# A change to a kernel

A Trainium2 kernel in raw Bass. Each change is traced through the code before it is run; then its result is given, and at the end why.

## The inputs

From the reference program:

~~~python
kernel_name = 'mk_macaron_d1_jaxref_r8_58b2b0'
~~~

The reference program's inputs, by name, type and shape:

~~~text
L0_attn_x: float32 [32, 256, 128]
L0_attn_Wq: float32 [128, 128]
L0_attn_bq: float32 [128]
L0_attn_Wk: float32 [128, 128]
L0_attn_bk: float32 [128]
L0_attn_Wv: float32 [128, 128]
L0_attn_bv: float32 [128]
L0_attn_gamma: float32 [128]
L0_attn_beta: float32 [128]
L0_ffn_k0: bool [256, 512]
L0_ffn_k1: bool [512, 512]
L0_ffn_k2: bool [512, 128]
L0_ffn_s0: float32 []
L0_ffn_s1: float32 []
L0_ffn_s2: float32 []
~~~

## The kernel

This version passes the check below. Parts that the changes do not touch are left out, as marked.

~~~python
import numpy as np
from contextlib import ExitStack
import concourse.bass as bass
from concourse import mybir
from concourse.alu_op_type import AluOpType as ALU
F32 = mybir.dt.float32
F16 = mybir.dt.float16
U8 = mybir.dt.uint8
ACT = mybir.ActivationFunctionType
AX = mybir.AxisListType
RMAX = bass.bass_isa.ReduceOp.max
P = 128
SEQ = 256
TILE = 512
TT = TILE // P
HEADS, HD = 16, 8
GROUPS, LANES = 4, 4
ROWS = 32
# ... lines 19 to 22 left out
UNITS = 32
PAIRS = UNITS // 2
HALF = 16
HB = 8
MAXES = HB // 2
HIDDEN = 512
KC = HIDDEN // P
EPS = 1e-5
XN_SCALE = 2.0 ** 8
W0_UNIT = 0.5
W1_UNIT = 2.0 ** -8
Q_MAX = 2.0 ** 13
M_UNIT = 2.0 ** -14
FFN_OUT = 0.5 * 2 * 2 / (XN_SCALE * W0_UNIT / 2 * W1_UNIT)
# ... lines 37 to 52 stand in the diff
Z_USES = 10
Q_SPREADS = PARTS + 1
SPREADS = Q_SPREADS + PARTS
SPREADS_FIRST = 4
PROBS = 6
# ... lines 58 to 70 stand in the diff
        self.t, self.par, self.cur, self.prev, self.prep = t, par, cur, prev, prep
        self.ffn_a, self.ffn_b = ffn_a, ffn_b
        self.pace = pace
        self.next_a, self.next_b = next_a, next_b
        self.own_contexts = own_contexts
        self.stats_a = cur and ffn_a is not None
        names = [n for n, _ in MISC if
                 (n in PREP_USES and prep) or (n in ("CT0", "CT1") and prev)]
        self.misc = {n: misc_base + i for i, n in enumerate(names)}
def macaron_layer(nc, x, wq, bq, wk, bk, wv, bv, gamma, beta, k0, k1, k2, s0, s1, s2, out):
    tokens = x.shape[0] * x.shape[1]
    TILES = tokens // TILE
    x_flat = x.rearrange("n s d -> (n s d)")
    out_flat = out.rearrange("n s d -> (n s d)")
    with ExitStack() as ctx:
        def sb(name, shape, dt=F32):
            return ctx.enter_context(nc.sbuf_tensor(name, shape, dt))
        def bank(name):
            return ctx.enter_context(nc.psum_tensor(name, [P, TILE], F32))
        def sem(name):
            return ctx.enter_context(nc.semaphore(name))
        ident = sb("ident", [P, P])
# ... lines 93 to 97 left out
        w0 = sb("w0", [P, HIDDEN], F16)
        w0_diff = sb("w0_diff", [P, HIDDEN], F16)
        w1 = sb("w1", [P, KC, HIDDEN], F16)
        w2 = sb("w2", [P, KC, P], F16)
# ... lines 102 to 106 left out
        ffn_scale = sb("ffn_scale", [P, 1])
# ... lines 108 to 123 left out
        gamma_b = sb("gamma_b", [P, P])
        beta_b = sb("beta_b", [P, P])
        bv_b = sb("bv_b", [P, P])
        minus_half = sb("minus_half", [P, TT])
        plus_half = sb("plus_half", [P, 3])
        eps = sb("eps", [P, TT])
        x0 = sb("x0", [P, TT, P])
        x1 = [sb(f"x1_{i}", [P, TT, P]) for i in range(2)]
        x2 = [sb(f"x2_{i}", [P, TT, P]) for i in range(2)]
        x3 = sb("x3", [P, TT, P])
        ffn_bn = sb("ffn_bn", [P, TT, 6])
        ffn_mv = sb("ffn_mv", [P, TT, 2])
        ffn_xc = sb("ffn_xc", [P, TT, P])
# ... lines 137 to 142 stand in the diff
        att_mv = sb("att_mv", [P, TT, 2])
        att_xc = sb("att_xc", [P, TT, P])
        att_ve = sb("att_ve", [P, TT])
        att_rs = sb("att_rs", [P, TT])
        att_xn = [sb(f"att_xn{i}", [P, TT, P]) for i in range(2)]
# ... lines 148 to 151 left out
        q_rows = [sb(f"q_rows{i}", [P, GROUPS, TILE], F16) for i in range(2)]
        k_rows = [sb(f"k_rows{i}", [P, GROUPS, TILE], F16) for i in range(2)]
# ... lines 154 to 160 left out
        probs = [sb(f"probs{i}", [P, LANES, TILE]) for i in range(PROBS)]
        ctx_t = sb("ctx_t", [P, GROUPS, SEQ])
        den = sb("den", [P, 2, HEADS])
        ctx_n = sb("ctx_n", [P, 2, P])
        att_y = sb("att_y", [P, 2, P])
        tail_bn = sb("tail_bn", [P, 2, 6])
        tail_mv = sb("tail_mv", [P, 2, 2])
        tail_xc = sb("tail_xc", [P, 2, P])
        tail_ve = sb("tail_ve", [P, 2])
        tail_rs = sb("tail_rs", [P, 2])
        tail_n = sb("tail_n", [P, 2, P])
        tail_g = sb("tail_g", [P, 2, P])
        xn_bv = [sb(f"xn_bv{i}", [P, TT, P]) for i in range(2)]
        x1_beta = [sb(f"x1_beta{i}", [P, TT, P]) for i in range(2)]
        ps_z = [bank(f"ps_z{i}") for i in range(2)]
        ps_s = ctx.enter_context(nc.psum_tensor("ps_s", [P, 2, TILE], F32))
# ... lines 177 to 182 stand in the diff
        s_tile1 = sem("tile1_loaded")
        s_x0 = sem("x0_loaded")
        s_out = sem("out_stored")
        s_const = sem("consts_made")
        s_vfill = [sem(f"v_cols{i}_filled") for i in range(2)]
        s_kfill = [sem(f"k_rows{i}_filled") for i in range(2)]
        s_setd = sem("setup_vector")
        s_setp = sem("setup_pool")
        s_wt = sem("wt_transposed")
        s_wthi = sem("wt_hi_made")
        s_w1 = sem("w1_made")
        f_bn, f_mv, f_rs, f_xn = sem("ffn_bn_done"), sem("ffn_mv_done"), sem("ffn_rstd_steps"), sem("ffn_xn_done")
        z_full, z_hi, z_free = sem("z_full"), sem("z_hi_made"), sem("z_free")
        a_bn, a_mv, a_rs, a_xn = sem("att_bn_done"), sem("att_mv_done"), sem("att_rstd_steps"), sem("att_xn_done")
        m_full, m_hi, m_free = sem("misc_full"), sem("misc_hi_made"), sem("misc_free")
        mt_full, mt_free = sem("max_transposed"), sem("max_copied")
        s_spread = sem("rows_spread")
        s_full, s_max = sem("scores_full"), sem("max_done")
        s_mscaled = sem("max_scaled")
        s_mparts = sem("max_parts_made")
        s_mrows = sem("max_rows_placed")
        t_full, s_exp = sem("shifted_scores_full"), sem("exp_done")
        c_full, c_free = sem("context_full"), sem("context_copied")
        s_den = sem("den_inverted")
        s_y = sem("att_y_done")
        t_bn, t_mv, t_rs = sem("tail_bn_done"), sem("tail_mv_done"), sem("tail_rstd_steps")
# ... lines 209 to 214 stand in the diff
        def second_ffn(tile):
            return 2 * tile + 5 if tile <= T - 5 else T + tile
        def full(t, r):
            return Iteration(t, r, ffn_a=second_ffn(t - 2), ffn_b=first_ffn(t + 2),
                             next_b=first_ffn(t + 3) if t + 3 < T else None, misc_base=6 * t + 2)
        head = [Iteration(0, 0, prev=False, ffn_b=2, next_b=3, misc_base=4, pace=PACE_ZERO),
# ... lines 221 to 232 stand in the diff
                steps(it)
            for t in range(LOOP_FROM, LOOP_TO):
                steps(full(t, t % 2))
            for it in tail:
                steps(it)
        CONST_IDENT, CONST_NORM = 4, 10
        SETD_W0, SETD_FFN, SETD_SQUARES, SETD_BOUND, SETD_FIT, SETD_ALL = 7, 11, 13, 15, 19, 24
# ... lines 240 to 257 stand in the diff
            return AT_STATS_B if it.prev else AT_STATS_B_ZERO
        def at_stats_prep(it):
            return AT_STATS_PREP if it.prev else AT_STATS_PREP_ZERO
        def ffn_work(it, s):
            if it.pace:
                f = it.ffn_b if it.ffn_a is None else it.ffn_a
                return [(f, it.ffn_b is None, it.pace[s])] if s in it.pace else []
            if 0 <= s < HALF and it.ffn_b is not None:
                return [(it.ffn_b, False, s)]
            if s >= HALF and it.ffn_a is not None:
# ... lines 268 to 283 stand in the diff
            return it.t - 1, 1 - it.par, when.get(s, ()) if it.prev else ()
        def pair_of(p):
            return p // (PAIRS // 2), p // 2 % GROUPS, 2 * (p % 2)
        def softmax_lane(p):
            return 2 - 2 * (p % 2)
# ... lines 289 to 293 left out
        def _(sp):
            def start_of(t):
                return t * (TILE * P) if isinstance(t, int) else sp.snap(t * (TILE * P))
            def tile_rows(flat, start):
                return flat[bass.ds(start, TILE * P)].rearrange("(b p a d) -> p b a d", b=2, p=P, a=2)
            def load_x(start):
                sp.dma_start(x0[:].rearrange("p (b a) d -> p b a d", b=2), tile_rows(x_flat, start)).then_inc(s_x0, 16)
            def store_x3(start):
                sp.dma_start(tile_rows(out_flat, start), x3[:].rearrange("p (b a) d -> p b a d", b=2)).then_inc(s_out, 16)
            def spread(par, lo, hi):
                for n in range(lo, hi):
                    if n < Q_SPREADS:
                        src = (qk_hi[0], qk_hi[0], qk_lo[0], no_max)[n]
# ... lines 307 to 311 left out
            def place_max(t, par, hb):
                sp.wait_ge(mt_free, 4 * t + hb + 1)
                b, g0 = hb // 2, 2 * (hb % 2)
                sp.dma_start(q_rows[par][PARTS::ROWS // 2, g0:g0 + 2, b * SEQ:(b + 1) * SEQ],
                             max_rows[:]).then_inc(s_mrows, 16)
# ... lines 317 to 334 left out
            def steps(it):
# ... lines 336 to 344 left out
                if not it.prev:
                    sp.wait_ge(m_free, it.misc["K"] + 1)
                    spread(1 - par, 0, SPREADS)
                    place_max(t, par, 0)
                if it.next_b is not None:
                    start = start_of(t + 3)
                    sp.wait_ge(z_free, Z_USES * (it.ffn_b + 1))
                    load_x(start)
                if it.prep and it.prev:
                    sp.wait_ge(m_free, it.misc["K"] + 1)
                    sp.wait_ge(t_full, PAIRS * t + 1)
                    spread(1 - par, 0, SPREADS_FIRST)
                if it.cur:
                    place_max(t, par, 1)
                if it.prep and it.prev:
# ... lines 360 to 372 stand in the diff
            g = nc.gpsimd
            g.memset(ident[:], 0.0).then_inc(s_const, 1)
# ... lines 375 to 379 left out
            g.memset(minus_half[:], -0.5).then_inc(s_const, 1)
            g.memset(plus_half[:], 0.5).then_inc(s_const, 1)
            g.memset(eps[:], EPS).then_inc(s_const, 1)
# ... lines 383 to 385 left out
            for j in range(LANES):
                last = g.tensor_copy(lane_order[:].rearrange("p (j i x e) -> p j i x e", j=LANES, x=2, e=2)[:, j],
                                     ident[:].rearrange("p (x j e i) -> p j i x e", x=2, j=LANES, e=2)[:, j])
            last.then_inc(s_const, 1)
            g.memset(k_rows[0][:], -1.0 / M_UNIT).then_inc(s_kfill[0], 1)
            def normalize(dst, src, mv, xc, ve, rs, n, steps_done, k, done):
                shape = [P, n, P]
                g.tensor_tensor(ve[:], mv[:, :, 1], eps[:, 0:n], ALU.add).then_inc(steps_done, 1)
                g.tensor_tensor(xc[:], src, mv[:, :, 0:1].broadcast_to(shape), ALU.subtract)
                pool.wait_ge(steps_done, k + 1)
# ... lines 396 to 401 stand in the diff
                normalize(ffn_xn[:], src[:], ffn_mv, ffn_xc, ffn_ve, ffn_rs, TT, f_rs, 2 * f, f_xn)
            def att_norm(t, par):
                pool.wait_ge(a_mv, t + 1)
                normalize(att_xn[par][:], x1[par][:], att_mv, att_xc, att_ve, att_rs, TT, a_rs, 2 * t, a_xn)
            def split_max(t, hb):
                n = 4 * t + hb
                pool.wait_ge(s_max, MAXES * (n + 1))
                at_least(pool, mt_full, n)
                g.tensor_tensor(max_scaled[:], row_max[hb % 2][:], max_unit[:], ALU.mult)
                g.tensor_tensor(max_parts[:, :, 0, :], row_max[hb % 2][:], max_unit[:], ALU.mult).then_inc(s_mscaled, 1)
                pool.wait_ge(s_mscaled, n + 1)
                g.tensor_tensor(max_parts[:, :, 1, :], max_scaled[:], max_parts[:, :, 0, :],
                                ALU.subtract).then_inc(s_mparts, 1)
            def tail_y(t, b, par, use):
                pool.wait_ge(s_base, t + 1)
                pool.wait_ge(m_free, use + 1)
                g.tensor_tensor(att_y[:], ctx_n[:], xn_bv[par][:, 2 * b:2 * b + 2, :], ALU.add).then_inc(s_y, 1)
            def tail_norm(t, b, par):
                n = 2 * t + b
                pool.wait_ge(t_mv, n + 1)
                normalize(tail_n[:], att_y[:], tail_mv, tail_xc, tail_ve, tail_rs, 2, t_rs, 2 * n, t_n)
                pool.wait_ge(t_n, 2 * n + 1)
                g.tensor_tensor(tail_g[:], tail_n[:], gamma_b[:].unsqueeze(1).broadcast_to([P, 2, P]),
                                ALU.mult).then_inc(t_n, 1)
                pool.wait_ge(t_n, 2 * n + 2)
                g.tensor_tensor(x2[par][:, 2 * b:2 * b + 2, :], tail_g[:], x1_beta[par][:, 2 * b:2 * b + 2, :],
                                ALU.add).then_inc(s_x2, 1)
# ... lines 429 to 446 left out
            def steps(it):
# ... lines 448 to 463 left out
                if it.prev:
                    tail_y(t - 1, 0, 1 - par, it.misc["CT0"])
                    tail_norm(t - 1, 0, 1 - par)
                if it.cur:
                    split_max(t, 1)
                    if not it.own_contexts:
# ... lines 470 to 484 stand in the diff
                return ps_z[use % 2]
            def ffn_transpose(f):
                at_least(pe, z_free, Z_USES * f - 1)
                pe.wait_ge(f_xn, f + 1)
                for i in range(TT):
                    last = pe.transpose(bank_of(0)[:, i * P:(i + 1) * P], ffn_xn[:, i, :], ident[:])
                last.then_inc(z_full, 1)
            def ffn_in(f, m):
                pe.wait_ge(z_free, Z_USES * f + 1 + max(0, m - 1))
                o = bank_of(1 + m)
                pe.matmul(o[:], w0[:, m * P:(m + 1) * P], ffn_hi[:, 0, :], start=True, stop=False)
                pe.matmul(o[:], w0[:, m * P:(m + 1) * P], ffn_lo[:, 0, :], start=False, stop=True).then_inc(z_full, 1)
            def ffn_mid(f, n):
                m, k = n // KC, n % KC
                o = bank_of(5 + m)
                pe.wait_ge(z_free, Z_USES * f + max(2 + k, 4 + m))
                w = w1[:, k, m * P:(m + 1) * P]
                pe.matmul(o[:], w, ffn_hi[:, 1 + k, :], start=(k == 0), stop=False)
                last = pe.matmul(o[:], w, ffn_lo[:, 1 + k, :], start=False, stop=(k == KC - 1))
                if k == KC - 1:
                    last.then_inc(z_full, 1)
            def ffn_out(f, i, k):
                o = bank_of(9)[:, i * P:(i + 1) * P]
                if i == 0:
                    pe.wait_ge(z_free, Z_USES * f + max(6 + k, 8))
                pe.matmul(o, ffn_hi[:, 5 + k, i * P:(i + 1) * P], w2[:, k, :], start=(i == 0 and k == 0),
                          stop=False)
                last = pe.matmul(o, ffn_lo[:, 5 + k, i * P:(i + 1) * P], w2[:, k, :], start=False,
                                 stop=(i == TT - 1 and k == KC - 1))
                if i == TT - 1 and k == KC - 1:
                    last.then_inc(z_full, 1)
            def ffn_piece(f, s):
                if s == 0:
                    ffn_transpose(f)
                elif s in FFN_IN:
                    ffn_in(f, FFN_IN[s])
                for at, lo, hi in FFN_MID:
                    if s == at:
                        for n in range(lo, hi):
                            ffn_mid(f, n)
# ... lines 525 to 530 stand in the diff
                at_least(pe, mt_free, last_max["m"])
                uses_done[0] = use + 1
            def att_transpose(t, par, use):
                misc_wait(use)
                pe.wait_ge(a_xn, t + 1)
                for i in range(TT):
                    last = pe.transpose(ps_m[:, i * P:(i + 1) * P], att_xn[par][:, i, :], ident[:])
                last.then_inc(m_full, 1)
            def project(w, use):
                misc_wait(use)
                n = 0
                for ww in (wt_hi, wt_lo):
                    for xx in (att_hi, att_lo):
                        last = pe.matmul(ps_m[:], ww[:, w, :], xx[:], start=(n == 0), stop=(n == 3))
                        n += 1
                last.then_inc(m_full, 1)
            def project_v(use):
                misc_wait(use)
                for i in range(TT):
                    n = 0
                    for xx in (att_hi, att_lo):
                        for ww in (wt_hi, wt_lo):
                            last = pe.matmul(ps_m[:, i * P:(i + 1) * P], xx[:, i * P:(i + 1) * P], ww[:, 2, :],
# ... lines 554 to 596 left out
            def context(t, par, grp):
                b, g = grp // GROUPS, grp % GROUPS
                n = 2 * GROUPS * t + grp
                pe.wait_ge(s_exp, 2 * n + 2)
                if g % 2 == 0:
                    at_least(pe, c_free, pairs_done[0])
                    at_least(pe, mt_free, last_max["c"])
                for a in range(2):
                    v = v_cols[par][:, 2 * b + a].rearrange("p h c -> p (h c)")
                    for j in range(LANES):
                        col = V_COLS * (2 * LANES * (g // 2) + 2 * j + g % 2) - CTX_ROWS * (g % 2)
                        last = pe.matmul(ps_c[ROWS * j:ROWS * (j + 1), 0:SEQ], v[:, col:col + ROWS],
                                         probs[n % PROBS][:, j, a * SEQ:(a + 1) * SEQ],
                                         start=(a == 0 and g % 2 == 0), stop=(a == 1 and g % 2 == 1))
                last.then_inc(c_full, 1)
                pairs_done[0] = GROUPS * t + (grp + 1) // 2
            def context_transpose(t, b, use):
                misc_wait(use)
                pe.wait_ge(c_free, GROUPS * t + 2 * (b + 1))
                for a in range(2):
                    for pair in range(2):
                        c = (2 * a + pair) * P
                        last = pe.transpose(ps_m[:, c:c + P], ctx_t[:, 2 * b + pair, a * P:(a + 1) * P], ident[:])
                last.then_inc(m_full, 1)
            def max_transpose(t, hb):
                if hb % 2:
                    at_least(pe, m_free, uses_done[0])
                    o = ps_m
                else:
                    at_least(pe, c_free, pairs_done[0])
                    o = ps_c
                at_least(pe, mt_free, 4 * t + hb)
                pe.wait_ge(s_mparts, 4 * t + hb + 1)
                for a in range(2):
                    last = pe.transpose(o[:].bitcast(F16)[0:4 * LANES, 2 * SEQ + a * P:2 * SEQ + (a + 1) * P],
                                        max_parts[:, a * LANES:(a + 1) * LANES].rearrange("p j c g -> p (j c g)"),
                                        ident16[:])
                last.then_inc(mt_full, 1)
                last_max["m" if hb % 2 else "c"] = 4 * t + hb + 1
# ... lines 636 to 666 left out
            def steps(it):
                t, par = it.t, it.par
                for s in range(UNITS):
# ... lines 670 to 688 left out
                    if it.prep:
# ... lines 690 to 692 left out
                            project(0, it.misc["Q"])
                        if s == at(it, "K"):
                            project(1, it.misc["K"])
# ... lines 696 to 703 stand in the diff
            def z_split(f, use):
                act.wait_ge(z_full, Z_USES * f + use + 1)
                a_.activation(ffn_hi[:, use, :], ps_z[use % 2][:], ACT.Relu if use else ACT.Copy,
                              scale=1.0 if use else XN_SCALE).then_inc(z_hi, 1)
            def ffn_piece(f, s):
                if s == 0:
                    z_split(f, 0)
                elif s in FFN_IN:
# ... lines 712 to 717 stand in the diff
            def qk_split(w, use):
                act.wait_ge(m_full, use + 1)
                a_.activation(qk_hi[w][:], ps_m[:], ACT.Identity, bias=b_fit[:, w:w + 1]).then_inc(m_hi, 1)
            def v_copy(t, par, use):
                act.wait_ge(m_full, use + 1)
                at_least(act, c_full, 2 * GROUPS * (t - 1))
# ... lines 724 to 737 stand in the diff
                at_least(act, s_mrows, 16 * (4 * t + hb))
                o = ps_m if hb % 2 else ps_c
                a_.activation(max_rows[:], o[:].bitcast(F16)[0:4 * LANES, 2 * SEQ:3 * SEQ], ACT.Copy).then_inc(mt_free, 1)
            def context_copy(t, grp):
                if grp % 2:
                    act.wait_ge(c_full, 2 * GROUPS * t + grp + 1)
                    a_.activation(ctx_t[:, grp // 2, :], ps_c[:, 0:SEQ], ACT.Copy).then_inc(c_free, 1)
            ffn_piece(0, 0)
            act.wait_ge(s_setd, SETD_W0)
            a_.activation(w1[:], k1_raw[:], ACT.Identity, bias=w1_scale[:, 1:2], scale=w1_scale[:, 0:1]).then_inc(s_w1, 1)
            for s in range(1, 16):
                ffn_piece(0, s)
                if s == AT_WT_HI:
                    act.wait_ge(s_wt, 1)
                    a_.activation(wt_hi[:].rearrange("p i n -> p (i n)"), ps_c[:, 0:3 * P], ACT.Copy).then_inc(s_wthi, 1)
# ... lines 753 to 772 left out
            def steps(it):
                t, par = it.t, it.par
                for s in range(UNITS):
# ... lines 776 to 779 left out
                    tile, _, pairs = softmax_pairs(it, s)
# ... lines 781 to 786 left out
                    tile, _, groups = contexts(it, s)
# ... lines 788 to 792 left out
                    if it.prep:
# ... lines 794 to 796 left out
                            qk_split(0, it.misc["Q"])
                        if s == at(it, "K"):
                            qk_split(1, it.misc["K"])
# ... lines 800 to 807 stand in the diff
            done = [0]
            def step(ins):
                done[0] += 1
                ins.then_inc(s_setd, 1)
# ... lines 812 to 873 left out
            def mean_var(bn, mv, n, mv_done):
                for i in range(n):
                    last = v.bn_aggr(mv[:, i, :], bn[:, i, :])
                last.then_inc(mv_done, 1)
            def ffn_stats(src):
                stats(src, ffn_bn, TT, f_bn)
            def ffn_mean_var(f):
                mean_var(ffn_bn, ffn_mv, TT, f_mv)
            def ffn_mean_var_wait(f):
                at_least(dve, f_xn, f)
                dve.wait_ge(f_bn, f + 1)
            def z_rest(f, use):
# ... lines 886 to 889 left out
                else:
                    v.scalar_tensor_tensor(out=ffn_lo[:, 0, :], in0=ps_z[0][:], scalar=XN_SCALE,
                                           in1=ffn_hi[:, 0, :], op0=ALU.mult, op1=ALU.subtract).then_inc(z_free, 1)
            def ffn_residual(f, src, dst, stored=None, based=None):
                dve.wait_ge(z_full, Z_USES * f + Z_USES)
                if based is not None:
                    dve.wait_ge(s_base, based)
                if stored is not None:
                    at_least(dve, s_out, 16 * stored)
                v.scalar_tensor_tensor(out=dst[:].rearrange("p t d -> p (t d)"), in0=ps_z[1][:],
                                       scalar=ffn_scale[:, 0:1], in1=src[:].rearrange("p t d -> p (t d)"),
                                       op0=ALU.mult, op1=ALU.add).then_inc(z_free, 1)
            def ffn_piece(f, s, src, dst, stored=None, based=None):
                if s == 0:
                    z_rest(f, 0)
                elif s in FFN_IN:
                    z_rest(f, 1 + FFN_IN[s])
                elif s in FFN_MID_DONE:
# ... lines 908 to 913 stand in the diff
            def att_mean_var_wait(t):
                at_least(dve, a_xn, t)
                dve.wait_ge(a_bn, t + 1)
            def att_rest(t):
                dve.wait_ge(m_hi, 3 * t + 1)
                v.scalar_tensor_tensor(out=att_lo[:], in0=ps_m[:], scalar=XN_SCALE, in1=att_hi[:],
                                       op0=ALU.mult, op1=ALU.subtract).then_inc(m_free, 1)
            def qk_rest(t, w):
                dve.wait_ge(m_hi, 3 * t + 2 + w)
                v.scalar_tensor_tensor(out=qk_lo[w][:], in0=ps_m[:], scalar=b_fit[:, w:w + 1], in1=qk_hi[w][:],
                                       op0=ALU.add, op1=ALU.subtract).then_inc(m_free, 1)
            def row_maxima(t, p):
                b, g, j = pair_of(p)
                hb = p // (HB // 2)
                dve.wait_ge(s_full, PAIRS * t + p + 1)
# ... lines 929 to 934 left out
            def context_den(t, b, use):
                dve.wait_ge(m_full, use + 1)
                v.reciprocal(den[:], contexts_by_head()[:, :, :, HD]).then_inc(s_den, 1)
            def context_norm(t, b):
                dve.wait_ge(s_den, 2 * t + b + 1)
                at_least(dve, s_y, 2 * t + b)
                v.tensor_tensor(ctx_n[:].rearrange("p a (h i) -> p a h i", i=HD), contexts_by_head()[:, :, :, 0:HD],
                                den[:].unsqueeze(3).broadcast_to([P, 2, HEADS, HD]), ALU.mult).then_inc(m_free, 1)
            def tail_stats(t, b):
                dve.wait_ge(s_y, 2 * t + b + 1)
                stats(att_y, tail_bn, 2, t_bn)
# ... lines 946 to 985 left out
            ffn_stats(x0)
            ffn_mean_var_wait(2)
            ffn_mean_var(2)
            def steps(it):
# ... lines 990 to 1002 stand in the diff
                    if norm_b:
# ... lines 1004 to 1011 stand in the diff
                        ffn_residual(second_ffn(t - 3), x2[1 - par], x3, stored=t - 3)
                    pieces = ffn_work(it, s - 1)
                    maxima_first = any(piece in FFN_MID_DONE for _, _, piece in pieces)
                    if maxima_first and it.cur and s % 2 == 0:
# ... lines 1016 to 1023 left out
                    if norm_prep:
                        mean_var(att_bn, att_mv, TT, a_mv)
                    if norm_b:
# ... lines 1027 to 1034 stand in the diff
                        if it.prev and s - 1 == at(it, f"CT{b}"):
                            context_den(t - 1, b, it.misc[f"CT{b}"])
                    if it.prev:
# ... lines 1038 to 1051 left out
                    if it.next_b is not None and s == stats_b[0]:
                        dve.wait_ge(s_x0, 16 * (t + 3))
                        ffn_stats(x0)
# ... lines 1055 to 1066 stand in the diff
    import concourse.bacc as bacc
    from concourse.bass_utils import run_bass_kernel_spmd
    nc = bacc.Bacc("TRN2", target_bir_lowering=False, num_devices=1)
# ... lines 1070 to 1081 left out
~~~

## The check

Each version is built for the chip and then run in the instruction-level simulator with its race detector on. The run must end, and the outputs must be finite and agree with the reference within bounds. A version can fail by a data race, a semaphore race, a deadlock, NaN or inf, wrong values, a read of memory that it has not written, or a refusal by the build. The simulator fills memory that was never written with NaN and refuses most reads of bytes that still belong to an earlier tile. The race detector takes semaphore waits and drains, with what follows from them, as order. Queue order serves between TensorE's matmuls and transposes, except in the row-tile case below; on another engine it does not order a compute instruction's write after an earlier compute instruction's read, whatever the distance. It also counts as data races, when nothing orders them, two engines on one PSUM bank and 32-partition quadrant, reads included; two matmuls from different row tiles of one tiling mode into one bank and quadrant; and two Pool instructions in which different Q7 cores both read or both write the same 16 partitions, the cores being counted from each operand's start partition. A wait on an engine's compute instruction covers its earlier compute instructions. Most reads of SBUF or PSUM bytes last written under another tensor's name are refused, padding included.

## Change 1, to the kernel above

~~~diff
--- before.py
+++ after.py
@@ -37,16 +37,13 @@
 PIECES = 16
 PACE_ZERO = {5 + piece: piece for piece in range(PIECES)}
 PACE_ALONE = {8 + piece * 23 // 15: piece for piece in range(PIECES)}
-PACE_LAST = {3 + piece: piece for piece in range(PIECES)}
 MISC = [("CT0", 7), ("LNT", 9), ("Q", 12), ("K", 14), ("CT1", 23), ("V", 29)]
 AT = dict(MISC)
 AT_ZERO = {"LNT": 2, "Q": 4, "K": 6, "V": 8}
 AT_OWN_LAST = {"CT0": 7, "CT1": 19}
-AT_LAST = {"CT0": 3, "CT1": 9}
 AT_CONTEXT = {0: (0, 1), 3: (2,), 4: (3,), 16: (4, 5), 19: (6,), 20: (7,)}
 AT_CONTEXT_EARLY = {0: (0, 1), 3: (2,), 5: (3,), 7: (4,), 8: (5,), 13: (6,), 16: (7,)}
 AT_CONTEXT_OWN = (21, 25, 29)
-AT_CONTEXT_LAST = (0, 3, 5, 7, 8)
 AT_MAX = (10, 19, 26, 3)
 AT_MAX_EARLY = (10, 17, 25, 2)
 PREP_USES = ("LNT", "Q", "K", "V")
@@ -58,13 +55,17 @@
 WARM_UP = 16
 AT_STATS_A, AT_STATS_B, AT_STATS_PREP = (3, 6), (23, 27), (19, 26)
 AT_STATS_A_ALONE, AT_STATS_B_ZERO, AT_STATS_PREP_ZERO = (3, 4), (28, 29), (25, 31)
-AT_STATS_NEXT_A, AT_STATS_NEXT_A_LAST = 27, 15
-AT_STATS_TAIL, AT_STATS_TAIL_EARLY, AT_STATS_TAIL_LAST = (11, 28), (11, 22), (8, 11)
+AT_STATS_SOLO = (27, 28)
+AT_STATS_TAIL, AT_STATS_TAIL_EARLY = (11, 28), (11, 22)
 FFN_IN = {2: 0, 3: 1, 4: 2, 5: 3}
 FFN_MID = tuple((6 + n, 2 * n, 2 * n + 2) for n in range(8))
 FFN_MID_DONE = {7: 0, 9: 1, 11: 2, 13: 3}
 FFN_OUT_AT = {14: (0, 1), 15: (2, 3)}
 FFN_RESIDUAL = 15
+SOLO_BANKS = (("z0", "z1", "z0", "z1", "z0", "s0", "s1", "t0", "t1", "z1"),
+              ("z0", "c", "m", "z0", "c", "s0", "s1", "t0", "t1", "z1"),)
+SOLO_IN_WAITS = ((1, 1, 2, 3), (1, 1, 1, 2),)
+SOLO_BEFORE_LAST, SOLO_LAST = 0, 1
 class Iteration:
     def __init__(self, t, par, cur=True, prev=True, prep=True, ffn_a=None, ffn_b=None,
                  next_a=None, next_b=None, misc_base=None, pace=None, own_contexts=False):
@@ -137,6 +138,10 @@
         ffn_ve = sb("ffn_ve", [P, TT])
         ffn_rs = sb("ffn_rs", [P, TT])
         ffn_xn = sb("ffn_xn", [P, TT, P])
+        solo_bn = sb("solo_bn", [P, TT, 6])
+        solo_mv = sb("solo_mv", [P, TT, 2])
+        solo_ve = sb("solo_ve", [P, TT])
+        solo_rs = sb("solo_rs", [P, TT])
         ffn_hi = sb("ffn_hi", [P, 9, TILE], F16)
         ffn_lo = sb("ffn_lo", [P, 9, TILE], F16)
         att_bn = sb("att_bn", [P, TT, 6])
@@ -177,6 +182,8 @@
         ps_t = ctx.enter_context(nc.psum_tensor("ps_t", [P, 2, TILE], F32))
         ps_c = bank("ps_c")
         ps_m = bank("ps_m")
+        solo_banks = {"z0": ps_z[0][:], "z1": ps_z[1][:], "s0": ps_s[:, 0, :], "s1": ps_s[:, 1, :],
+                      "t0": ps_t[:, 0, :], "t1": ps_t[:, 1, :], "c": ps_c[:], "m": ps_m[:]}
         s_ffn_in = sem("ffn_params_loaded")
         s_proj_in = sem("projections_loaded")
         s_norm_in = sem("gamma_beta_bv_loaded")
@@ -209,6 +216,11 @@
         t_n = sem("tail_steps")
         s_x2 = sem("x2_done")
         s_base = sem("tail_base_done")
+        q_mv, q_rs, q_xn = sem("solo_mv_done"), sem("solo_rstd_steps"), sem("solo_xn_done")
+        q_full = [sem(f"solo{n}_full") for n in range(len(SOLO_BANKS))]
+        q_hi = [sem(f"solo{n}_hi_made") for n in range(len(SOLO_BANKS))]
+        q_lo = [sem(f"solo{n}_lo_made") for n in range(len(SOLO_BANKS))]
+        s_vec = sem("vector_norm_steps")
         T = TILES
         def first_ffn(tile):
             return tile if tile <= 3 else 2 * tile - 4
@@ -221,12 +233,10 @@
                 Iteration(1, 1, ffn_b=3, next_b=4, misc_base=8)]
         LOOP_FROM, LOOP_TO = 2, TILES - 2
         tail = [Iteration(T - 2, 0, ffn_a=second_ffn(T - 4), misc_base=6 * (T - 2) + 2, pace=PACE_ALONE),
-                Iteration(T - 1, 1, prep=False, ffn_a=second_ffn(T - 3), next_a=second_ffn(T - 2),
-                          misc_base=6 * (T - 1) + 2, pace=PACE_ALONE, own_contexts=True),
-                Iteration(T, 0, cur=False, prep=False, ffn_a=second_ffn(T - 2),
-                          next_a=second_ffn(T - 1), misc_base=6 * (T - 1) + 4, pace=PACE_LAST)]
-        LAST_FFN = second_ffn(T - 1)
-        assert LAST_FFN == 2 * T - 1
+                Iteration(T - 1, 1, prep=False, ffn_a=second_ffn(T - 3), misc_base=6 * (T - 1) + 2,
+                          pace=PACE_ALONE, own_contexts=True)]
+        L, L_PAR, L_USE = T - 1, (T - 1) % 2, 6 * (T - 1) + 4
+        FFN_OF_L3 = second_ffn(T - 3)
         assert (LOOP_TO - LOOP_FROM) % 2 == 0 and LOOP_FROM % 2 == 0
         def run(eng, steps):
             for it in head:
@@ -240,18 +250,15 @@
         AT_WT, AT_WT_HI, AT_WT_LO = 11, 12, 13
         FIRST = {3: "LNT", 4: "Q", 5: "K", 6: "V"}
         def at(it, name):
-            if not it.cur:
-                return AT_LAST[name]
             if it.own_contexts:
                 return AT_OWN_LAST[name]
             return (AT if it.prev else AT_ZERO)[name]
         def at_max(it):
             return AT_MAX_EARLY if it.own_contexts else AT_MAX
         def at_max_last(it):
-            return at_max(it)[3] if it.cur else 1
+            return at_max(it)[3]
         def at_tails(it):
-            return (AT_STATS_TAIL_LAST if not it.cur else AT_STATS_TAIL_EARLY if it.own_contexts
-                    else AT_STATS_TAIL)
+            return AT_STATS_TAIL_EARLY if it.own_contexts else AT_STATS_TAIL
         def at_stats_a(it):
             return AT_STATS_A_ALONE if it.pace else AT_STATS_A
         def at_stats_b(it):
@@ -268,16 +275,12 @@
                 return [(it.ffn_a, True, s - HALF)]
             return []
         def softmax_pairs(it, s):
-            if not it.cur:
-                return it.t - 1, 1 - it.par, (HALF // 2 + s,) if s < HALF // 2 else ()
             if s % 2:
                 return it.t, it.par, ()
             if s < HALF:
                 return it.t - 1, 1 - it.par, ((s + HALF) // 2,) if it.prev else ()
             return it.t, it.par, ((s - HALF) // 2,)
         def contexts(it, s):
-            if not it.cur:
-                return it.t - 1, 1 - it.par, (AT_CONTEXT_LAST.index(s) + 3,) if s in AT_CONTEXT_LAST else ()
             if it.own_contexts and s in AT_CONTEXT_OWN:
                 return it.t, it.par, (AT_CONTEXT_OWN.index(s),)
             when = AT_CONTEXT_EARLY if it.own_contexts else AT_CONTEXT
@@ -360,13 +363,14 @@
                     spread(1 - par, SPREADS_FIRST, SPREADS)
                 if it.cur:
                     place_max(t, par, 2)
-                if not it.cur:
-                    start = start_of(t - 2)
-                    sp.wait_ge(z_free, Z_USES * (it.ffn_a + 1))
-                    store_x3(start)
             run(sp, steps)
-            sp.wait_ge(z_free, Z_USES * (LAST_FFN + 1))
-            store_x3(start_of(TILES - 1))
+            sp.wait_ge(z_free, Z_USES * (FFN_OF_L3 + 1))
+            store_x3(start_of(T - 3))
+            place_max(L, L_PAR, 3)
+            sp.wait_ge(q_lo[SOLO_BEFORE_LAST], Z_USES)
+            store_x3(start_of(T - 2))
+            sp.wait_ge(q_lo[SOLO_LAST], Z_USES)
+            store_x3(start_of(T - 1))
             sp.wait_ge(s_out, 16 * TILES)
         @block.gpsimd
         def _(pool):
@@ -396,6 +400,13 @@
                 g.tensor_tensor(rs[:], ve[:], minus_half[:, 0:n], ALU.pow).then_inc(steps_done, 1)
                 pool.wait_ge(steps_done, k + 2)
                 g.tensor_tensor(dst, xc[:], rs[:].unsqueeze(2).broadcast_to(shape), ALU.mult).then_inc(done, 1)
+            def inverse_deviation(rs, ve, mv, n, steps_done, k):
+                g.tensor_tensor(ve[:], mv[:, :, 1], eps[:, 0:n], ALU.add).then_inc(steps_done, 1)
+                pool.wait_ge(steps_done, k + 1)
+                g.tensor_tensor(rs[:], ve[:], minus_half[:, 0:n], ALU.pow).then_inc(steps_done, 1)
+            def solo_deviation(n):
+                pool.wait_ge(q_mv, n + 1)
+                inverse_deviation(solo_rs, solo_ve, solo_mv, TT, q_rs, 2 * n)
             def ffn_norm(f, src):
                 at_least(pool, z_full, Z_USES * f - (Z_USES - 1))
                 pool.wait_ge(f_mv, f + 1)
@@ -470,15 +481,21 @@
                         split_max(t, 2)
                 if it.prev:
                     tail_y(t - 1, 1, 1 - par, it.misc["CT1"])
+                if it.own_contexts:
+                    split_max(t, 2)
                 if it.next_b is not None:
                     ffn_norm(it.next_b, x0)
                 if it.prev:
                     tail_norm(t - 1, 1, 1 - par)
                 if it.own_contexts:
-                    split_max(t, 2)
-                if it.next_a is not None:
-                    ffn_norm(it.next_a, x2[1 - par])
+                    solo_deviation(SOLO_BEFORE_LAST)
             run(pool, steps)
+            split_max(L, 3)
+            tail_y(L, 0, L_PAR, L_USE)
+            tail_norm(L, 0, L_PAR)
+            pool.wait_ge(t_mv, 2 * L + 2)
+            inverse_deviation(tail_rs, tail_ve, tail_mv, 2, t_rs, 4 * L + 2)
+            solo_deviation(SOLO_LAST)
         @block.tensor
         def _(pe):
             def bank_of(use):
@@ -525,6 +542,34 @@
                 for k in FFN_OUT_AT.get(s, ()):
                     for i in range(TT):
                         ffn_out(f, i, k)
+            def solo_bank(n, use):
+                return solo_banks[SOLO_BANKS[n][use]]
+            def solo_transpose(n):
+                pe.wait_ge(q_xn, n + 1)
+                for i in range(TT):
+                    last = pe.transpose(solo_bank(n, 0)[:, i * P:(i + 1) * P], ffn_xn[:, i, :], ident[:])
+                last.then_inc(q_full[n], 1)
+            def solo_in(n, m):
+                pe.wait_ge(q_lo[n], SOLO_IN_WAITS[n][m])
+                w, o = w0[:, m * P:(m + 1) * P], solo_bank(n, 1 + m)
+                pe.matmul(o, w, ffn_hi[:, 0, :], start=True, stop=False)
+                pe.matmul(o, w, ffn_lo[:, 0, :], start=False, stop=True).then_inc(q_full[n], 1)
+            def solo_mid(n, k, m):
+                pe.wait_ge(q_lo[n], 2 + k)
+                w, o = w1[:, k, m * P:(m + 1) * P], solo_bank(n, 5 + m)
+                pe.matmul(o, w, ffn_hi[:, 1 + k, :], start=(k == 0), stop=False)
+                last = pe.matmul(o, w, ffn_lo[:, 1 + k, :], start=False, stop=(k == KC - 1))
+                if k == KC - 1:
+                    last.then_inc(q_full[n], 1)
+            def solo_out(n, k):
+                pe.wait_ge(q_lo[n], 6 + k)
+                for i in range(TT):
+                    o = solo_bank(n, 9)[:, i * P:(i + 1) * P]
+                    pe.matmul(o, ffn_hi[:, 5 + k, i * P:(i + 1) * P], w2[:, k, :], start=(i == 0 and k == 0), stop=False)
+                    last = pe.matmul(o, ffn_lo[:, 5 + k, i * P:(i + 1) * P], w2[:, k, :], start=False,
+                                     stop=(i == TT - 1 and k == KC - 1))
+                if k == KC - 1:
+                    last.then_inc(q_full[n], 1)
             pairs_done, uses_done, last_max = [0], [0], {"c": 0, "m": 0}
             def misc_wait(use):
                 at_least(pe, m_free, use)
@@ -696,8 +741,67 @@
                         if s == at(it, "V"):
                             project_v(it.misc["V"])
             run(pe, steps)
-            for s in range(16):
-                ffn_piece(LAST_FFN, s)
+            def last_shifted(s):
+                p = HALF // 2 + s
+                if p % (HB // 2) == 0:
+                    pe.wait_ge(s_mrows, 16 * (4 * L + p // (HB // 2) + 1))
+                if s == 1:
+                    pe.wait_ge(s_max, PAIRS * (L + 1))
+                else:
+                    pe.wait_ge(s_exp, PAIRS * L + (p if s == 0 else p - 1))
+                b, g, _ = pair_of(p)
+                for a in range(2):
+                    for i in range(2):
+                        r = slice(ROWS * (softmax_lane(p) + i), ROWS * (softmax_lane(p) + i + 1))
+                        c = b * SEQ + a * P
+                        last = pe.matmul((ps_s if s % 2 else ps_t)[:, i, a * SEQ:(a + 1) * SEQ], k_rows[L_PAR][r, g, c:c + P],
+                                         q_rows[L_PAR][r, g, b * SEQ:(b + 1) * SEQ], start=True, stop=True)
+                last.then_inc(t_full, 1)
+            n = SOLO_BEFORE_LAST
+            for s in range(HALF // 2):
+                last_shifted(s)
+                if s == 0:
+                    context(L, L_PAR, 3)
+                elif s == 1:
+                    max_transpose(L, 3)
+                elif s == 2:
+                    context_transpose(L, 0, L_USE)
+                elif s == 3:
+                    context(L, L_PAR, 4)
+                    pe.wait_ge(z_free, Z_USES * (FFN_OF_L3 + 1))
+                    solo_transpose(n)
+                elif s == 4:
+                    solo_in(n, 0)
+                elif s == 5:
+                    context(L, L_PAR, 5)
+                    solo_in(n, 1)
+                elif s == 6:
+                    solo_in(n, 2)
+            context(L, L_PAR, 6)
+            solo_in(n, 3)
+            context(L, L_PAR, 7)
+            for m in range(KC):
+                solo_mid(n, 0, m)
+            context_transpose(L, 1, L_USE + 1)
+            for k in range(1, KC):
+                for m in range(KC):
+                    solo_mid(n, k, m)
+            n = SOLO_LAST
+            solo_transpose(n)
+            solo_out(n - 1, 0)
+            solo_out(n - 1, 1)
+            solo_in(n, 0)
+            pe.wait_ge(m_free, L_USE + 2)
+            solo_in(n, 1)
+            solo_out(n - 1, 2)
+            solo_out(n - 1, 3)
+            solo_in(n, 2)
+            solo_in(n, 3)
+            for k in range(KC):
+                for m in range(KC):
+                    solo_mid(n, k, m)
+            for k in range(KC):
+                solo_out(n, k)
         @block.scalar
         def _(act):
             a_ = nc.scalar
@@ -712,6 +816,10 @@
                     z_split(f, 1 + FFN_IN[s])
                 elif s in FFN_MID_DONE:
                     z_split(f, 5 + FFN_MID_DONE[s])
+            def solo_split(n, use):
+                act.wait_ge(q_full[n], use + 1)
+                a_.activation(ffn_hi[:, use, :], solo_banks[SOLO_BANKS[n][use]], ACT.Relu if use else ACT.Copy,
+                              scale=1.0 if use else XN_SCALE).then_inc(q_hi[n], 1)
             def att_split(use):
                 act.wait_ge(m_full, use + 1)
                 a_.activation(att_hi[:], ps_m[:], ACT.Copy, scale=XN_SCALE).then_inc(m_hi, 1)
@@ -724,14 +832,14 @@
                 a_.activation(v_cols[par][:].rearrange("p t h c -> p (t h) c")[:, :, 0:HD],
                               ps_m[:].rearrange("p (n i) -> p n i", i=HD), ACT.Copy,
                               scale=v_unscale[:, 0:1]).then_inc(m_free, 1)
-            def exps(t, p):
+            def exps(t, p, o=ps_t):
                 grp = p // 2
                 act.wait_ge(t_full, PAIRS * t + p + 1)
                 n = 2 * GROUPS * t + grp
                 if p % 2 == 0:
                     at_least(act, c_full, n - PROBS + 1)
                 j = softmax_lane(p)
-                a_.activation(probs[n % PROBS][:, j:j + 2, :], ps_t[:], ACT.Exp,
+                a_.activation(probs[n % PROBS][:, j:j + 2, :], o[:], ACT.Exp,
                               scale=score_scale[:, 0:1]).then_inc(s_exp, 1)
             def copy_max(t, hb):
                 act.wait_ge(mt_full, 4 * t + hb + 1)
@@ -800,8 +908,24 @@
                         if s == at(it, "V"):
                             v_copy(t + 1, 1 - par, it.misc["V"])
             run(act, steps)
-            for s in range(16):
-                ffn_piece(LAST_FFN, s)
+            for s in range(HALF // 2):
+                exps(L, HALF // 2 + s, ps_s if s % 2 else ps_t)
+                if s == 0:
+                    context_copy(L, 3)
+                elif s == 1:
+                    copy_max(L, 3)
+                elif s == 6:
+                    context_copy(L, 5)
+            n = SOLO_BEFORE_LAST
+            act.wait_ge(q_hi[n], 3)
+            solo_split(n, 3)
+            solo_split(n, 4)
+            context_copy(L, 7)
+            for use in range(5, 9):
+                solo_split(n, use)
+            n = SOLO_LAST
+            for use in range(9):
+                solo_split(n, use)
         @block.vector
         def _(dve):
             v = nc.vector
@@ -908,6 +1032,45 @@
                     z_rest(f, 5 + FFN_MID_DONE[s])
                 elif s == FFN_RESIDUAL:
                     ffn_residual(f, src, dst, stored, based)
+            vec_done = [0]
+            def vec_step(ins):
+                vec_done[0] += 1
+                ins.then_inc(s_vec, 1)
+            def vec_so_far():
+                dve.wait_ge(s_vec, vec_done[0])
+            def scale_rows(dst, src, mv, rs, n):
+                for i in range(n):
+                    last = v.tensor_scalar(dst[:, i, :], src[:, i, :], mv[:, i, 0:1], rs[:, i:i + 1],
+                                           ALU.subtract, ALU.mult)
+                return last
+            def solo_stats(src, bn, mv):
+                for i in range(TT):
+                    last = v.bn_stats(bn[:, i, :], src[:, i, :])
+                vec_step(last)
+                vec_so_far()
+                for i in range(TT):
+                    last = v.bn_aggr(mv[:, i, :], bn[:, i, :])
+                last.then_inc(q_mv, 1)
+            def solo_norm(n, src):
+                dve.wait_ge(q_rs, 2 * n + 2)
+                scale_rows(ffn_xn, src, solo_mv, solo_rs, TT).then_inc(q_xn, 1)
+            def solo_split(n, use):
+                dve.wait_ge(q_full[n], use + 1)
+                o = solo_banks[SOLO_BANKS[n][use]]
+                v.tensor_scalar(ffn_hi[:, use, :], o, 0.0 if use else XN_SCALE, None,
+                                ALU.max if use else ALU.mult).then_inc(q_hi[n], 1)
+            def solo_rest(n, use):
+                dve.wait_ge(q_hi[n], use + 1)
+                v.scalar_tensor_tensor(out=ffn_lo[:, use, :], in0=solo_banks[SOLO_BANKS[n][use]],
+                                       scalar=0.0 if use else XN_SCALE, in1=ffn_hi[:, use, :],
+                                       op0=ALU.max if use else ALU.mult, op1=ALU.subtract).then_inc(q_lo[n], 1)
+            def solo_residual(n, src, dst, stored=None):
+                dve.wait_ge(q_full[n], Z_USES)
+                if stored is not None:
+                    dve.wait_ge(s_out, 16 * stored)
+                v.scalar_tensor_tensor(out=dst[:].rearrange("p t d -> p (t d)"), in0=solo_banks[SOLO_BANKS[n][9]],
+                                       scalar=ffn_scale[:, 0:1], in1=src[:].rearrange("p t d -> p (t d)"),
+                                       op0=ALU.mult, op1=ALU.add).then_inc(q_lo[n], 1)
             def att_stats(par, f):
                 dve.wait_ge(z_free, Z_USES * (f + 1))
                 stats(x1[par], att_bn, TT, a_bn)
@@ -990,13 +1153,11 @@
                 t, par = it.t, it.par
                 for s in range(UNITS):
                     next_prep = it.ffn_b is not None
-                    at_next_a = AT_STATS_NEXT_A if it.cur else AT_STATS_NEXT_A_LAST
                     tails = at_tails(it)
                     stats_a, stats_b, stats_prep = at_stats_a(it), at_stats_b(it), at_stats_prep(it)
                     norm_prep = next_prep and s == stats_prep[1]
                     norm_b = it.next_b is not None and s == stats_b[1]
                     norm_a = it.stats_a and s == stats_a[1]
-                    norm_next_a = it.next_a is not None and s == at_next_a + 1
                     norm_tail = it.prev and s - 1 in tails
                     if norm_prep:
                         att_mean_var_wait(t + 2)
@@ -1004,8 +1165,6 @@
                         ffn_mean_var_wait(it.next_b)
                     if norm_a:
                         ffn_mean_var_wait(it.ffn_a)
-                    if norm_next_a:
-                        ffn_mean_var_wait(it.next_a)
                     if norm_tail:
                         dve.wait_ge(t_bn, 2 * (t - 1) + tails.index(s - 1) + 1)
                     if s == 0 and t - 1 >= 2:
@@ -1027,8 +1186,9 @@
                         ffn_mean_var(it.next_b)
                     if norm_a:
                         ffn_mean_var(it.ffn_a)
-                    if norm_next_a:
-                        ffn_mean_var(it.next_a)
+                    if it.own_contexts and s == AT_STATS_SOLO[1]:
+                        dve.wait_ge(z_full, Z_USES * it.ffn_a + 1)
+                        solo_norm(SOLO_BEFORE_LAST, x2[1 - par])
                     if norm_tail:
                         mean_var(tail_bn, tail_mv, 2, t_mv)
                     for b in range(2):
@@ -1055,12 +1215,53 @@
                     if it.stats_a and s == stats_a[0]:
                         dve.wait_ge(s_x2, 2 * (t - 1))
                         ffn_stats(x2[par])
-                    if it.next_a is not None and s == at_next_a:
+                    if it.own_contexts and s == AT_STATS_SOLO[0]:
                         dve.wait_ge(s_x2, 2 * t)
-                        ffn_stats(x2[1 - par])
+                        solo_stats(x2[1 - par], solo_bn, solo_mv)
             run(dve, steps)
-            for s in range(16):
-                ffn_piece(LAST_FFN, s, x2[(TILES - 1) % 2], x3, stored=TILES - 1)
+            n = SOLO_BEFORE_LAST
+            ffn_residual(FFN_OF_L3, x2[1 - T % 2], x3, stored=T - 3)
+            context_den(L, 0, L_USE)
+            context_norm(L, 0)
+            solo_split(n, 0)
+            solo_rest(n, 0)
+            solo_split(n, 1)
+            solo_rest(n, 1)
+            tail_stats(L, 0)
+            dve.wait_ge(t_bn, 2 * L + 1)
+            mean_var(tail_bn, tail_mv, 2, t_mv)
+            solo_split(n, 2)
+            for use in range(2, 5):
+                solo_rest(n, use)
+            context_den(L, 1, L_USE + 1)
+            context_norm(L, 1)
+            dve.wait_ge(m_free, L_USE + 2)
+            dve.wait_ge(s_x2, 2 * L + 1)
+            v.tensor_tensor(att_y[:], ctx_n[:], xn_bv[L_PAR][:, 2:4, :], ALU.add).then_inc(s_y, 1)
+            tail_stats(L, 1)
+            dve.wait_ge(t_bn, 2 * L + 2)
+            mean_var(tail_bn, tail_mv, 2, t_mv)
+            dve.wait_ge(t_rs, 4 * L + 4)
+            vec_step(scale_rows(tail_n, att_y, tail_mv, tail_rs, 2))
+            vec_so_far()
+            vec_step(v.tensor_tensor(tail_g[:], tail_n[:], gamma_b[:].unsqueeze(1).broadcast_to([P, 2, P]), ALU.mult))
+            vec_so_far()
+            v.tensor_tensor(x2[L_PAR][:, 2:4, :], tail_g[:], x1_beta[L_PAR][:, 2:4, :], ALU.add).then_inc(s_x2, 1)
+            dve.wait_ge(s_x2, 2 * T)
+            solo_stats(x2[L_PAR], solo_bn, solo_mv)
+            dve.wait_ge(q_full[n], 1)
+            solo_norm(SOLO_LAST, x2[L_PAR])
+            solo_rest(n, 5)
+            solo_rest(n, 6)
+            solo_rest(n + 1, 0)
+            solo_rest(n, 7)
+            solo_rest(n, 8)
+            solo_rest(n + 1, 1)
+            solo_residual(n, x2[T % 2], x3, stored=T - 2)
+            n = SOLO_LAST
+            for use in range(2, 9):
+                solo_rest(n, use)
+            solo_residual(n, x2[L_PAR], x3, stored=T - 1)
 NAMES = ["L0_attn_x", "L0_attn_Wq", "L0_attn_bq", "L0_attn_Wk", "L0_attn_bk", "L0_attn_Wv", "L0_attn_bv",
          "L0_attn_gamma", "L0_attn_beta", "L0_ffn_k0", "L0_ffn_k1", "L0_ffn_k2", "L0_ffn_s0", "L0_ffn_s1", "L0_ffn_s2"]
 def kernel(**inputs):
~~~

### Trace

1. Inventory, in diff order.
- Constants: `PACE_LAST`, `AT_LAST`, `AT_CONTEXT_LAST` go. `AT_STATS_SOLO`, `SOLO_BANKS`, `SOLO_IN_WAITS` come.
- SBUF: `solo_bn`, `solo_mv`, `solo_ve`, `solo_rs`, 96+32+16+16 = 160 bytes per partition. Bank aliases are views of existing PSUM.
- Ten semaphores: `q_mv`, `q_rs`, `q_xn`, three pairs `q_full/q_hi/q_lo`, `s_vec`.
- Iteration T is removed from `tail`; its `at`, `softmax_pairs` and `contexts` branches go too.
- SP: stores of T-3, T-2, T-1 and `place_max(L, L_PAR, 3)` after `run`.
- Pool: `split_max(t, 2)` moves before `tail_norm(t-1, 1)`; `solo_deviation`; a hand-written tail for L.
- PE: `solo_*`, `last_shifted`, straight-line end. ACT: `exps` gains `o`, plus `solo_split`. DVE: solo helpers, s=27 and s=28 inserts, straight-line end.

2. Numbering. `(LOOP_TO - LOOP_FROM)` is even, so T is even and L = T-1 has parity 1. Misc uses of iteration L are 6L+2 and 6L+3, so `L_USE` = 6L+4 is the next one. `second_ffn(T-3)` = 2T-3, giving a final `z_free` of 10(2T-2). `x2[1 - T % 2]` = x2[1] holds tile T-3, and `x2[T % 2]` = x2[0] holds T-2. The parities match.

3. Counts. `q_full[n]`: transpose 1, in 4, mid 4, out 1, total 10. `q_lo[n]`: nine rests and the residual, total 10 = `Z_USES`, as SP waits. `q_hi[0]` is raised by DVE for uses 0 to 2, then by ACT. Can a wait meet mixed increments? ACT first does `act.wait_ge(q_hi[n], 3)`, so the values 1 to 3 come from DVE alone.

4. Banks, n=0: z0,z1,z0,z1,z0. `solo_in` m=1 rewrites z0 after `q_lo` ≥ 1; m=2 rewrites z1 after ≥ 2; m=3 rewrites z0 after ≥ 3. Each value is the rest of that bank's former use. `solo_mid` writes s0,s1,t0,t1; are the exps finished? `context(L, L_PAR, 7)` precedes it and waits `s_exp` ≥ 2(8L+7)+2 = 16L+16, all sixteen. Use 9 in z1 follows `q_lo` ≥ 6, past use 3.

5. Banks, n=1: z0,c,m,z0,c. The z0 transpose follows `solo_mid(0,3,*)` with `q_lo[0]` ≥ 5, so use 4 was read. Bank c: `context_transpose(L,1)` waited `c_free` ≥ 4L+4. Bank m: `pe.wait_ge(m_free, L_USE + 2)`, the last `context_norm`. m=2 on z0 needs `q_lo[1]` ≥ 1 and m=3 on c needs ≥ 2, both as listed. Mid on s0..t1 follows `solo_out(0,3)`, which waited `q_lo[0]` ≥ 9. z1 again at use 9: `q_lo[1]` ≥ 6 comes from DVE after `solo_residual(0)`.

6. `last_shifted`. s=0: p=8, waits rows 16(4L+3) and `s_exp` 16L+8, so ps_t is free. s=1: p=9 into ps_s, waits all 16(L+1) maxima. s=2: `s_exp` ≥ 16L+9, so p=8 has left ps_t. s=3: ≥ 16L+10, so p=9 has left ps_s. s=7: ≥ 16L+14, so p=13 is out. Different row tiles in one bank? i=0 always targets bank 0 and i=1 bank 1; ps_t sees even p only (lanes 2,3), ps_s odd p only (lanes 0,1). The Trainium skill's "PSUM — Partial Sum Buffer" makes different row tiles into one bank × quadrant the hazard; earlier users with other lanes are separated by the exp and max waits.

7. Does the end deadlock? `max_transpose(L,3)` at s=1 needs Pool `split_max(L,3)`, whose maxima are all DVE work of iteration L. ACT `copy_max` frees it, and SP `place_max` waits `mt_free` 4L+4 plus the T-3 residual, which DVE runs first and PE's last piece (8+23 = s 31) already fed. Then p=12 proceeds. DVE `context_norm(L,0)` needs the s=2 transpose; `solo_split(0,0)` needs the s=3 one. PE s=4 needs `q_lo` 1, s=6 needs 2, `solo_in(0,3)` needs 3, which DVE reaches after `tail_stats(L,0)`; that needs Pool's `tail_y`, whose `m_free` L_USE+1 is already met.

8. Later: ACT splits 3 and 4 need `q_full[0]` 4 and 5, issued before PE's `context(7)`. `context_copy(7)` follows, then `context_transpose(L,1)`. DVE rests 2 to 4 precede `context_den(L,1)` and need nothing later on PE. `solo_transpose(1)` needs DVE `solo_norm(1)`, which needs Pool's tail only. DVE alternates rests 5,6,(1,0),7,8,(1,1); PE issues outs 0,1, in 0, in 1, outs 2,3 in compatible order. `solo_residual(0)` needs out 3 and the T-3 store. No cycle closes.

9. Moved `split_max(t,2)`: it waits `s_max` 16L+12, maxima of pairs 0 to 11. `tail_norm` behind it feeds DVE only at s=27 through `s_x2`. The exact unit of `row_maxima` is left out; PE's max transpose for hb 2 at unit 25, and in old code the same Pool wait, place pair 11 around s=22. PE needs only `s_mparts`, now sooner.

10. Same-engine reuse on DVE. Second `bn_stats` into `solo_bn` after the first `bn_aggr` read: `q_mv` → Pool → `q_rs` ≥ 2 waited by DVE. `solo_mv` rewritten after the first `scale_rows`: `q_xn` → PE transpose → `q_full[0]` waited. `solo_ve` on Pool: the second use waits `q_mv` 2, downstream of `q_rs` 2. `ffn_xn` n=0: old reader covered by `dve.wait_ge(z_full, Z_USES * it.ffn_a + 1)`; n=1 by `q_full[0]` ≥ 1.

11. Tail on DVE. Writing `att_y`: Pool's reader is covered by `s_x2` ≥ 2L+1, and its own `bn_stats` by `t_bn` 2L+1. `ctx_n` is read after `m_free` L_USE+2. `xn_bv` and `x1_beta` come transitively: Pool waited `s_base` L+1 before `s_y` 2L+1. Is `s_base` for L made inside iteration L? The producer is left out, but residuals of tile t+2 overwrite `x1` behind `based`, which places it early. `tail_n`, `tail_g`: Pool readers end at `s_x2` 2L+1. `tail_mv` RAW goes through `t_mv` → `t_rs` 4L+4 (k = 4L+2, two increments). `tail_bn`: `t_mv` → Pool → `s_x2`. `x2[1]` rewrite after the T-3 residual read: `z_free` → PE → `q_full[0]`. For Pool's half, `t_mv` 2L+1 is raised after that residual.

12. `ffn_hi/lo` reuse: n=0 follows `z_free` 10(2T-2) through PE's transpose. n=1 uses 0 to 4 follow all n=0 mids in PE order; uses 5 to 8 need `q_full[1]` ≥ 6, after every `solo_out(0,*)`. x3: `s_out` 16(T-3), 16(T-2), 16(T-1) match the stores so far.

13. Legality: `tensor_scalar` takes two fp32 `[P,1]` scalars (the same dtype, as the VectorE page of the Trainium skill requires) or an immediate; each DVE op has one PSUM tensor input, and Pool touches only SBUF. fp16 outputs go to SBUF. Hi and lo of relu(z) use the same max and subtract, so values agree.

14. Weighing: no fault found. The riskiest new access is DVE's write of `att_y` beside Pool's normalization, closed by `dve.wait_ge(s_x2, 2 * L + 1)`; next is mid on ps_s/ps_t, closed by the `s_exp` wait in `context(L, L_PAR, 7)`. The remaining doubt lies in left-out pacing lines. The forecast is a pass.

Verdict before the run: it passes the check (chance of passing: 84 in 100).

### Result

The version passed the check. It also gave the right result on a Trainium2 chip.

## Why change 1 passed

A near version deadlocked:

~~~text
DeadlockException: Deadlock detected!
simulate(): machine quiescent with 22 timeline(s) still parked — deadlock:
  core 0 I-11640: parked on SemWait { wait: SyncWait { sync_type: semaphore, id: 151, ant_name: Some("solo_full"), wait_mode: sem_ge_imm, wait_value: Some(11), wait_reg: None }, receive_overhead_ns: 8 }
  core 0 I-13925: parked on SemWait { wait: SyncWait { sync_type: semaphore, id: 152, ant_name: Some("solo_hi_made"), wait_mode: sem_ge_imm, wait_value: Some(10), wait_reg: None }, receive_overhead_ns: 7 }
[cut]
~~~

From that version to this one (the hunks that bear on the fault; 9 others are left out):

~~~diff
--- before.py
+++ after.py
@@ -216,5 +217,8 @@
         s_x2 = sem("x2_done")
         s_base = sem("tail_base_done")
-        q_xn, q_full, q_hi, q_lo = sem("solo_xn_done"), sem("solo_full"), sem("solo_hi_made"), sem("solo_lo_made")
+        q_mv, q_rs, q_xn = sem("solo_mv_done"), sem("solo_rstd_steps"), sem("solo_xn_done")
+        q_full = [sem(f"solo{n}_full") for n in range(len(SOLO_BANKS))]
+        q_hi = [sem(f"solo{n}_hi_made") for n in range(len(SOLO_BANKS))]
+        q_lo = [sem(f"solo{n}_lo_made") for n in range(len(SOLO_BANKS))]
         s_vec = sem("vector_norm_steps")
         T = TILES
@@ -533,19 +549,19 @@
                 for i in range(TT):
                     last = pe.transpose(solo_bank(n, 0)[:, i * P:(i + 1) * P], ffn_xn[:, i, :], ident[:])
-                last.then_inc(q_full, 1)
+                last.then_inc(q_full[n], 1)
             def solo_in(n, m):
-                pe.wait_ge(q_lo, Z_USES * n + SOLO_IN_WAITS[n][m])
+                pe.wait_ge(q_lo[n], SOLO_IN_WAITS[n][m])
                 w, o = w0[:, m * P:(m + 1) * P], solo_bank(n, 1 + m)
                 pe.matmul(o, w, ffn_hi[:, 0, :], start=True, stop=False)
-                pe.matmul(o, w, ffn_lo[:, 0, :], start=False, stop=True).then_inc(q_full, 1)
+                pe.matmul(o, w, ffn_lo[:, 0, :], start=False, stop=True).then_inc(q_full[n], 1)
             def solo_mid(n, k, m):
-                pe.wait_ge(q_lo, Z_USES * n + 2 + k)
+                pe.wait_ge(q_lo[n], 2 + k)
                 w, o = w1[:, k, m * P:(m + 1) * P], solo_bank(n, 5 + m)
                 pe.matmul(o, w, ffn_hi[:, 1 + k, :], start=(k == 0), stop=False)
                 last = pe.matmul(o, w, ffn_lo[:, 1 + k, :], start=False, stop=(k == KC - 1))
                 if k == KC - 1:
-                    last.then_inc(q_full, 1)
+                    last.then_inc(q_full[n], 1)
             def solo_out(n, k):
-                pe.wait_ge(q_lo, Z_USES * n + 6 + k)
+                pe.wait_ge(q_lo[n], 6 + k)
                 for i in range(TT):
                     o = solo_bank(n, 9)[:, i * P:(i + 1) * P]
@@ -554,5 +570,5 @@
                                      stop=(i == TT - 1 and k == KC - 1))
                 if k == KC - 1:
-                    last.then_inc(q_full, 1)
+                    last.then_inc(q_full[n], 1)
             pairs_done, uses_done, last_max = [0], [0], {"c": 0, "m": 0}
             def misc_wait(use):
@@ -802,7 +818,7 @@
                     z_split(f, 5 + FFN_MID_DONE[s])
             def solo_split(n, use):
-                act.wait_ge(q_full, Z_USES * n + use + 1)
+                act.wait_ge(q_full[n], use + 1)
                 a_.activation(ffn_hi[:, use, :], solo_banks[SOLO_BANKS[n][use]], ACT.Relu if use else ACT.Copy,
-                              scale=1.0 if use else XN_SCALE).then_inc(q_hi, 1)
+                              scale=1.0 if use else XN_SCALE).then_inc(q_hi[n], 1)
             def att_split(use):
                 act.wait_ge(m_full, use + 1)
@@ -1038,26 +1051,25 @@
                 for i in range(TT):
                     last = v.bn_aggr(mv[:, i, :], bn[:, i, :])
-                vec_step(last)
-                vec_so_far()
-            def solo_norm(src):
-                inverse_deviation(solo_rs, solo_mv)
+                last.then_inc(q_mv, 1)
+            def solo_norm(n, src):
+                dve.wait_ge(q_rs, 2 * n + 2)
                 scale_rows(ffn_xn, src, solo_mv, solo_rs, TT).then_inc(q_xn, 1)
             def solo_split(n, use):
-                dve.wait_ge(q_full, Z_USES * n + use + 1)
+                dve.wait_ge(q_full[n], use + 1)
                 o = solo_banks[SOLO_BANKS[n][use]]
                 v.tensor_scalar(ffn_hi[:, use, :], o, 0.0 if use else XN_SCALE, None,
-                                ALU.max if use else ALU.mult).then_inc(q_hi, 1)
+                                ALU.max if use else ALU.mult).then_inc(q_hi[n], 1)
             def solo_rest(n, use):
-                dve.wait_ge(q_hi, 9 * n + use + 1)
+                dve.wait_ge(q_hi[n], use + 1)
                 v.scalar_tensor_tensor(out=ffn_lo[:, use, :], in0=solo_banks[SOLO_BANKS[n][use]],
                                        scalar=0.0 if use else XN_SCALE, in1=ffn_hi[:, use, :],
-                                       op0=ALU.max if use else ALU.mult, op1=ALU.subtract).then_inc(q_lo, 1)
+                                       op0=ALU.max if use else ALU.mult, op1=ALU.subtract).then_inc(q_lo[n], 1)
             def solo_residual(n, src, dst, stored=None):
-                dve.wait_ge(q_full, Z_USES * n + Z_USES)
+                dve.wait_ge(q_full[n], Z_USES)
                 if stored is not None:
                     dve.wait_ge(s_out, 16 * stored)
                 v.scalar_tensor_tensor(out=dst[:].rearrange("p t d -> p (t d)"), in0=solo_banks[SOLO_BANKS[n][9]],
                                        scalar=ffn_scale[:, 0:1], in1=src[:].rearrange("p t d -> p (t d)"),
-                                       op0=ALU.mult, op1=ALU.add).then_inc(q_lo, 1)
+                                       op0=ALU.mult, op1=ALU.add).then_inc(q_lo[n], 1)
             def att_stats(par, f):
                 dve.wait_ge(z_free, Z_USES * (f + 1))
~~~

The fragile place is the overlap of the two last FFNs on PE. `solo_transpose(n)` for `SOLO_LAST` and `solo_in(n, 0)` are issued before `solo_out(n - 1, 2)` and `solo_out(n - 1, 3)`. FFN 0 is therefore unfinished when FFN 1 begins. `q_full = [sem(f"solo{n}_full") ...]` and its `q_hi` and `q_lo` siblings keep each count separate.

The near version used one semaphore for both FFNs, with offsets such as `Z_USES * n + use + 1`. After FFN 0's transpose, four ins and four mids, `q_full` is 9, and FFN 1's transpose makes it 10. ACT's `solo_split(1, 0)` needs 11, which is the message's `solo_full` wait. DVE, past rests 5 and 6, needs `q_hi` at 9 + 0 + 1 = 10, the `solo_hi_made` wait. PE's `solo_in(1, 0)` needs `q_lo` at 10 + 1 = 11, while it stands at 7; that PE wait is not among the printed lines. The three wait on each other.

With separate semaphores the same places need `q_full[1]` 1, `q_hi[1]` 1 and `q_lo[1]` 1, which follow in turn. The rule comes from the code: a cumulative threshold presumes that all earlier increments precede it. The near version's changed rstd arithmetic was not judged by that run.

The trace in hindsight. The forecast was right. Step 8 decided it, with step 3's per-FFN counts: it set DVE's rests 5, 6, (1,0), 7, 8, (1,1) against PE's order. One phrase there is false: solo_norm(1) "needs Pool's tail only". It also waits `dve.wait_ge(q_full[n], 1)`, and DVE gets there only past `context_den(L, 1, L_USE + 1)`, which needs PE's second context transpose. Both come earlier on PE, so the conclusion stands. Step 9 rests on the left-out body of `row_maxima` and on guessed pacing. Step 11 infers the time of `s_base` for L from `based`, though its producer is left out. The pass settles both doubts for this build. Step 14 names `att_y` as riskiest and omits the interleaved counts.

To carry over. When two instances of a staged pipeline are interleaved, replay each engine's issue order with real semaphore values. A shared cumulative count offset by instance works only if the earlier instance has made all its increments by then.
